# Six hand-off semaphores given an initial count of one by their owning engine, with the waits on them renumbered, in a two-layer adjacency GRU kernel

A Trainium2 kernel in raw Bass, reviewed for correctness before it was run.

## The reference

~~~python
import numpy as np
import jax
import jax.numpy as jnp
def _softmax(x, axis=-1):
    return jax.nn.softmax(x, axis=axis)
def _gelu(x):
    return jax.nn.gelu(x, approximate=True)
def _silu(x):
    return jax.nn.silu(x)
def _sigmoid(x):
    return jax.nn.sigmoid(x)
def _layernorm(x, axis=-1, eps=1e-05):
    m = jnp.mean(x, axis=axis, keepdims=True)
    v = jnp.var(x, axis=axis, keepdims=True)
    return (x - m) / jnp.sqrt(v + eps)
def _scatter_add(tgt, idx, src, axis=0):
    return tgt.at[idx].add(src)
def _segment_sum(src, seg, n):
    return jax.ops.segment_sum(src, seg, n)
kernel_name = 'mk_adj_preln_d1_adj_r2_b6136f'
def setup_inputs(seed: int=0):
    np.random.seed(seed)
    _w = jnp.asarray
    def _rec_inputs():
        import jax
        import jax.numpy as jnp
        _gk = jax.random.key(seed)
        x = 0.0002141 + 1 * jax.random.normal(jax.random.fold_in(_gk, 1), (8192, 64), jnp.float32)
        _w = (1.0 + jnp.arange(8192, dtype=jnp.float32)) ** (-0.5)
        _w = _w / _w.mean()
        _pij = jnp.clip(0.000976562 * _w[:, None] * _w[None, :], 0.0, 1.0)
        _a = jax.random.uniform(jax.random.fold_in(_gk, 2), (8192, 8192)) < _pij
        _a = jnp.logical_or(_a, jnp.eye(8192, dtype=bool))
        _af = _a.astype(jnp.float32)
        _af = _af * jax.random.uniform(jax.random.fold_in(_gk, 3), (8192, 8192), jnp.float32, 0.05, 1)
        adj = _af
        return (x, adj)
    x, adj = _rec_inputs()
    def _L0_gnn_setup():
        import jax, jax.numpy as jnp
        import numpy as np
        N, D = (6144, 64)
        def _ggc(x, adj, W, wih, whh, bih, bhh):
            m = adj @ (x @ W)
            gi = m @ wih.T + bih
            gh = x @ whh.T + bhh
            i_r, i_z, i_n = jnp.split(gi, 3, axis=-1)
            h_r, h_z, h_n = jnp.split(gh, 3, axis=-1)
            r = jax.nn.sigmoid(i_r + h_r)
            z = jax.nn.sigmoid(i_z + h_z)
            n = jnp.tanh(i_n + r * h_n)
            return (1.0 - z) * n + z * x
        key = jax.random.key(seed)
        ks = jax.random.split(key, 8)
        s = 1.0 / np.sqrt(D)
        return {'x': jax.random.normal(ks[0], (N, D), jnp.float32), 'adj': jax.random.uniform(ks[1], (N, N), jnp.float32), 'W1': jax.random.normal(ks[2], (D, D), jnp.float32) * s, 'wih1': jax.random.normal(ks[3], (3 * D, D), jnp.float32) * s, 'whh1': jax.random.normal(ks[4], (3 * D, D), jnp.float32) * s, 'bih1': jnp.zeros((3 * D,), jnp.float32), 'bhh1': jnp.zeros((3 * D,), jnp.float32), 'W2': jax.random.normal(ks[5], (D, D), jnp.float32) * s, 'wih2': jax.random.normal(ks[6], (3 * D, D), jnp.float32) * s, 'whh2': jax.random.normal(ks[7], (3 * D, D), jnp.float32) * s, 'bih2': jnp.zeros((3 * D,), jnp.float32), 'bhh2': jnp.zeros((3 * D,), jnp.float32)}
    _L0_gnn_all = _L0_gnn_setup()
    _L0_gnn_in = {k: v for k, v in _L0_gnn_all.items() if k in ('W1', 'wih1', 'whh1', 'bih1', 'bhh1', 'W2', 'wih2', 'whh2', 'bih2', 'bhh2')}
    del _L0_gnn_all
    return {'x': x, 'adj': adj, 'L0_gnn_W1': _L0_gnn_in['W1'], 'L0_gnn_wih1': _L0_gnn_in['wih1'], 'L0_gnn_whh1': _L0_gnn_in['whh1'], 'L0_gnn_bih1': _L0_gnn_in['bih1'], 'L0_gnn_bhh1': _L0_gnn_in['bhh1'], 'L0_gnn_W2': _L0_gnn_in['W2'], 'L0_gnn_wih2': _L0_gnn_in['wih2'], 'L0_gnn_whh2': _L0_gnn_in['whh2'], 'L0_gnn_bih2': _L0_gnn_in['bih2'], 'L0_gnn_bhh2': _L0_gnn_in['bhh2']}
def reference(x, adj, L0_gnn_W1, L0_gnn_wih1, L0_gnn_whh1, L0_gnn_bih1, L0_gnn_bhh1, L0_gnn_W2, L0_gnn_wih2, L0_gnn_whh2, L0_gnn_bih2, L0_gnn_bhh2):
    import jax
    import jax.numpy as jnp
    def _L0_gnn_ref(x, adj, W1, wih1, whh1, bih1, bhh1, W2, wih2, whh2, bih2, bhh2):
        import jax, jax.numpy as jnp
        import numpy as np
        N, D = (6144, 64)
        def _ggc(x, adj, W, wih, whh, bih, bhh):
            m = adj @ (x @ W)
            gi = m @ wih.T + bih
            gh = x @ whh.T + bhh
            i_r, i_z, i_n = jnp.split(gi, 3, axis=-1)
            h_r, h_z, h_n = jnp.split(gh, 3, axis=-1)
            r = jax.nn.sigmoid(i_r + h_r)
            z = jax.nn.sigmoid(i_z + h_z)
            n = jnp.tanh(i_n + r * h_n)
            return (1.0 - z) * n + z * x
        h = jax.nn.relu(_ggc(x, adj, W1, wih1, whh1, bih1, bhh1))
        return jax.nn.relu(_ggc(h, adj, W2, wih2, whh2, bih2, bhh2))
    h = jnp.maximum(_layernorm(x, axis=-1), 0.0)
    x = x + _L0_gnn_ref(h, adj, L0_gnn_W1, L0_gnn_wih1, L0_gnn_whh1, L0_gnn_bih1, L0_gnn_bhh1, L0_gnn_W2, L0_gnn_wih2, L0_gnn_whh2, L0_gnn_bih2, L0_gnn_bhh2)
    return x
_drawn_inputs = setup_inputs
def setup_inputs(seed=0):
    import zlib
    import numpy as np
    out = dict(_drawn_inputs(seed))
    spreads = {'L0_gnn_bih1': (0.0, 0.328),
     'L0_gnn_bhh1': (0.0, 0.573),
     'L0_gnn_bih2': (0.0, 0.33),
     'L0_gnn_bhh2': (0.0, 0.543)}
    factors = {}
    for name, (base, spread) in spreads.items():
        noise = np.random.default_rng([zlib.crc32(name.encode()), seed]).standard_normal(out[name].shape)
        drawn = base * np.exp(spread * noise) if base else spread * noise
        out[name] = jnp.asarray(drawn.astype(out[name].dtype))
    for name, factor in factors.items():
        out[name] = (out[name] * factor).astype(out[name].dtype)
    return out
~~~

## The kernel before

This version passed the check below.

~~~python
import concourse.bass as bass
from concourse import mybir
from contextlib import ExitStack
def adjacency_gru_two_layers(nc: bass.Bass, adj: bass.AP, x: bass.AP, consts: bass.AP, out: bass.AP):
    fp32, bf16 = mybir.dt.float32, mybir.dt.bfloat16
    ALU, ACT, AX = mybir.AluOpType, mybir.ActivationFunctionType, mybir.AxisListType
    N, D = 8192, 64
    P = 128
    BLK = 512
    NB = N // BLK
    C = BLK // P
    FAR = NB - 2
    RING = FAR // 2
    STAGES = 2
    TILES = NB * NB
    PAIRS = FAR // 2
    Q = 4
    BQ = NB // Q
    EPS = 1e-5
    Y2, Y1 = slice(0, D), slice(D, 2 * D)
    LO, HI = slice(0, D), slice(D, 2 * D)
    WG = [slice(0, 256), slice(256, 512)]
    BIAS = [slice(512, 768), slice(768, 1024)]
    BHH = [slice(1024, 1152), slice(1152, 1280)]
    W = [slice(1280, 1344), slice(1344, 1408)]
    IDENT = slice(1408, 1536)
    ctx = ExitStack()
    with ctx:
        def sb(name, shape, dt=fp32):
            return ctx.enter_context(nc.sbuf_tensor(name, shape, dt))
        def pb(name, shape):
            return ctx.enter_context(nc.psum_tensor(name, shape, fp32))
        def sem(name):
            return ctx.enter_context(nc.semaphore(name))
        cst = sb("cst", [P, 1536])
        eps = sb("eps", [P, 1])
        zeros = sb("zeros", [P, BLK], bf16)
        y = sb("y", [P, NB, C, 2 * D])
        feat = sb("feat", [P, NB, BLK])
        h_tok = sb("h_tok", [P, NB * C, D])
        ring = sb("ring", [P, RING, C, BLK])
        near = sb("near", [P, 2, C, BLK])
        diag = sb("diag", [P, C, BLK])
        stage = sb("stage", [P, STAGES, C, 2 * D])
        cat = sb("cat", [P, BLK])
        m_sum = sb("m_sum", [P, BLK])
        m_up = sb("m_up", [P, BLK])
        m_diag_up = sb("m_diag_up", [P, BLK])
        gates = sb("gates", [P, C, 256])
        rz = sb("rz", [P, C, 2 * D])
        n_pre = sb("n_pre", [P, C, D])
        n_gate = sb("n_gate", [P, C, D])
        h_mix = sb("h_mix", [P, C, D])
        h_new = sb("h_new", [P, C, D])
        hT_new = sb("hT_new", [D, BLK])
        y2_new = sb("y2_new", [P, C, D])
        x_blk = sb("x_blk", [P, C, D])
        ln_stat = sb("ln_stat", [P, Q, 3, BQ * C])
        ln_sq = diag[:, :, :].rearrange("p c (k d) -> p (c k) d", d=D)
        acc_low = pb("acc_low", [P, BLK])
        acc_up = pb("acc_up", [P, BLK])
        acc_a = pb("acc_a", [P, BLK])
        acc_b = pb("acc_b", [P, BLK])
        g_ps = pb("g_ps", [P, C, 256])
        t_ps = pb("t_ps", [P, BLK])
        y_ps = pb("y_ps", [P, C, D])
        consts_in = sem("consts_in")
        x_in = [sem(f"x_in{k}") for k in range(Q)]
        zeros_set = sem("zeros_set")
        eps_set = sem("eps_set")
        x_squared = sem("x_squared")
        x_centred = sem("x_centred")
        squares_summed = sem("squares_summed")
        std_ready = sem("std_ready")
        h0_ready = sem("h0_ready")
        h0_transposed = sem("h0_transposed")
        h0T_copied = sem("h0T_copied")
        y1_multiplied = sem("y1_multiplied")
        y1_copied = sem("y1_copied")
        ring_in = [sem(f"ring_in{k}") for k in range(RING)]
        near_in = sem("near_in")
        diag_in = sem("diag_in")
        stage_ready = sem("stage_ready")
        tile_done = sem("tile_done")
        up_read = sem("up_read")
        low_read = sem("low_read")
        up_moved = sem("up_moved")
        low_moved = sem("low_moved")
        diag_moved = sem("diag_moved")
        cat_h = sem("cat_h")
        cat_m = sem("cat_m")
        gates_done = sem("gates_done")
        gates_ready = sem("gates_ready")
        rz_ready = sem("rz_ready")
        n_pre_ready = sem("n_pre_ready")
        n_ready = sem("n_ready")
        h_new_ready = sem("h_new_ready")
        hT_done = sem("hT_done")
        hT_ready = sem("hT_ready")
        h_kept = sem("h_kept")
        y2_done = sem("y2_done")
        y2_new_ready = sem("y2_new_ready")
        y2_ready = sem("y2_ready")
        diag_m2_done = sem("diag_m2_done")
        near_m2_done = sem("near_m2_done")
        diag_m2_moved = sem("diag_m2_moved")
        near_m2_moved = sem("near_m2_moved")
        held_read = sem("held_read")
        x_blk_in = sem("x_blk_in")
        x_blk_used = sem("x_blk_used")
        out_ready = sem("out_ready")
        out_written = sem("out_written")
        dve_step = sem("dve_step")
        sp_passed = sem("sp_passed")
        pool_passed = sem("pool_passed")
        dve_passed = sem("dve_passed")
        block = ctx.enter_context(nc.Block())
        def within(v, low, high):
            if isinstance(v, int):
                return v
            return nc.s_assert_within(v, low, high, skip_runtime_bounds_check_because="the branch taken bounds it")
        @block.sync
        def _(sp):
            sp.dma_start(h_tok[:, 0:BQ * C, :], x[:, 0:BQ * C, :]).then_inc(x_in[0], 16)
            sp.dma_start(cst[:, :], consts).then_inc(consts_in, 16)
            for k in range(1, Q):
                part = slice(k * BQ * C, (k + 1) * BQ * C)
                sp.dma_start(h_tok[:, part, :], x[:, part, :]).then_inc(x_in[k], 16)
            for q in range(RING):
                sp.dma_start(ring[:, q], adj[0, q]).then_inc(ring_in[q], 16)
            with sp.Fori(0, NB) as t:
                for q in range(FAR):
                    if q == RING:
                        slot = sp.snap(t & 1)
                        sp.wait_ge(held_read, t)
                        sp.sem_inc(sp_passed, 1)
                        sp.dma_start(near[:, slot], adj[t, NB - 1]).then_inc(near_in, 16)
                        sp.dma_start(diag[:, :, :], adj[t, NB - 2]).then_inc(diag_in, 16)
                    done = sp.snap(NB * t + q + 1)
                    if q < RING:
                        sp.wait_ge(tile_done, done)
                        sp.sem_inc(sp_passed, 1)
                        sp.dma_start(ring[:, q], adj[t, q + RING]).then_inc(ring_in[q], 16)
                    else:
                        with sp.If(t < NB - 1):
                            row = sp.snap(within(t + 1, 1, NB - 1))
                            sp.wait_ge(tile_done, done)
                            sp.sem_inc(sp_passed, 1)
                            sp.dma_start(ring[:, q - RING], adj[row, q - RING]).then_inc(ring_in[q - RING], 16)
                        with sp.Else():
                            sp.wait_ge(tile_done, done)
                            sp.sem_inc(sp_passed, 1)
                            sp.dma_start(ring[:, q - RING], adj[0, q - RING]).then_inc(ring_in[q - RING], 16)
            def load_again(j, q, done, least=0):
                s = q % RING
                row_a = sp.snap(within(FAR - j, 0, NB - 1))
                if least > q:
                    sp.wait_ge(tile_done, done)
                    sp.sem_inc(sp_passed, 1)
                    sp.dma_start(ring[:, s], adj[row_a, q]).then_inc(ring_in[s], 16)
                    return
                def row_b():
                    row = sp.snap(within(j, 0, q))
                    col = sp.snap(within(q - j, 0, q))
                    sp.wait_ge(tile_done, done)
                    sp.sem_inc(sp_passed, 1)
                    sp.dma_start(ring[:, s], adj[row, col]).then_inc(ring_in[s], 16)
                if q >= PAIRS - 1:
                    row_b()
                    return
                with sp.If(j > q):
                    sp.wait_ge(tile_done, done)
                    sp.sem_inc(sp_passed, 1)
                    sp.dma_start(ring[:, s], adj[row_a, q]).then_inc(ring_in[s], 16)
                with sp.Else():
                    row_b()
            with sp.Fori(0, PAIRS) as j:
                for q in range(FAR):
                    done = sp.snap(TILES + FAR * j + q + 1)
                    if q < RING:
                        load_again(j, q + RING, done)
                    else:
                        with sp.If(j < PAIRS - 1):
                            load_again(within(j + 1, 1, PAIRS - 1), q - RING, done, 1)
                        with sp.Else():
                            sp.wait_ge(tile_done, done)
                            sp.sem_inc(sp_passed, 1)
                            sp.dma_start(ring[:, q - RING], adj[PAIRS, q - RING]).then_inc(ring_in[q - RING], 16)
        @block.gpsimd
        def _(pool):
            def stage_first(s, t, need):
                b = s % STAGES
                if s == NB - 2:
                    g, split = t + 1, NB - 1
                elif s == NB - 1:
                    g, split = t, None
                else:
                    g, split = t + 2 + s, NB - 2 - s
                if split is None or isinstance(t, int):
                    g = g if isinstance(g, int) else pool.snap(g)
                    need()
                    pool.tensor_copy(stage[:, b, :, Y1], y[:, g, :, Y1]).then_inc(stage_ready, 1)
                    return
                with pool.If(t < split):
                    gu = pool.snap(within(g, 0, NB - 1))
                    need()
                    pool.tensor_copy(stage[:, b, :, Y1], y[:, gu, :, Y1]).then_inc(stage_ready, 1)
                with pool.Else():
                    gl = pool.snap(within(g - NB, 0, NB - 1))
                    need()
                    pool.tensor_copy(stage[:, b, :, :], y[:, gl, :, :]).then_inc(stage_ready, 1)
            def stage_again(s, j, need, least=0):
                b = s % STAGES
                if least > s:
                    ga = pool.snap(within(NB - j + s, 0, NB - 1))
                    need()
                    pool.tensor_copy(stage[:, b, :, Y2], y[:, ga, :, Y2]).then_inc(stage_ready, 1)
                    return
                if s >= PAIRS - 1:
                    need()
                    pool.tensor_copy(stage[:, b, :, Y2], y[:, s + 2, :, Y2]).then_inc(stage_ready, 1)
                    return
                with pool.If(j > s):
                    ga = pool.snap(within(NB - j + s, 0, NB - 1))
                    need()
                    pool.tensor_copy(stage[:, b, :, Y2], y[:, ga, :, Y2]).then_inc(stage_ready, 1)
                with pool.Else():
                    need()
                    pool.tensor_copy(stage[:, b, :, Y2], y[:, s + 2, :, Y2]).then_inc(stage_ready, 1)
            def keep_h(row, count):
                at = pool.snap(row * C) if not isinstance(row, int) else row * C
                pool.wait_ge(hT_ready, count)
                pool.sem_inc(pool_passed, 1)
                pool.tensor_copy(feat[LO, row], hT_new[:, :])
                pool.tensor_copy(h_tok[:, bass.ds(at, C), :], h_new[:, :, :]).then_inc(h_kept, 1)
            def cat_hidden(row, count):
                pool.wait_ge(gates_done, count)
                pool.sem_inc(pool_passed, 1)
                pool.tensor_copy(cat[LO, :], feat[LO, row]).then_inc(cat_h, 1)
            pool.memset(eps[:, :], EPS).then_inc(eps_set, 1)
            pool.memset(zeros[:, :], 0.0).then_inc(zeros_set, 1)
            pool.wait_ge(y1_copied, NB)
            for s in range(STAGES):
                stage_first(s, 0, lambda: None)
            with pool.Fori(0, NB) as t:
                for s in range(NB):
                    n = s + STAGES
                    done = pool.snap(NB * t + s + 1)
                    def need():
                        pool.wait_ge(tile_done, done)
                        pool.sem_inc(pool_passed, 1)
                    if n == FAR - 1:
                        pool.wait_ge(y2_ready, t)
                        pool.sem_inc(pool_passed, 1)
                    if n < NB:
                        stage_first(n, t, need)
                    else:
                        with pool.If(t < NB - 1):
                            stage_first(n - NB, within(t + 1, 1, NB - 1), need)
                    if s == FAR - 4:
                        with pool.If(t >= 1):
                            keep_h(pool.snap(within(t - 1, 0, NB - 2)), t)
                    if s == FAR - 2:
                        cat_hidden(t, t)
            keep_h(NB - 1, NB)
            pool.wait_ge(h_kept, NB)
            cat_hidden(NB - 1, NB)
            pool.wait_ge(tile_done, TILES)
            for s in range(STAGES):
                pool.tensor_copy(stage[:, s, :, Y2], y[:, s + 2, :, Y2]).then_inc(stage_ready, 1)
            with pool.Fori(0, PAIRS) as j:
                for s in range(FAR):
                    n = s + STAGES
                    done = pool.snap(TILES + FAR * j + s + 1)
                    def need():
                        pool.wait_ge(tile_done, done)
                        pool.sem_inc(pool_passed, 1)
                    if n < FAR:
                        if n == FAR - 1:
                            pool.wait_ge(y2_ready, NB)
                        stage_again(n, j, need)
                    else:
                        with pool.If(j < PAIRS - 1):
                            stage_again(n - FAR, within(j + 1, 1, PAIRS - 1), need, 1)
                        with pool.Else():
                            need()
                            pool.tensor_copy(stage[:, n - FAR, :, Y2], y[:, PAIRS + 2 + n - FAR, :, Y2])\
                                .then_inc(stage_ready, 1)
                    if s == 2:
                        with pool.If(j >= 1):
                            cat_hidden(pool.snap(within(j - 1, 0, PAIRS - 1)), NB + 2 * j)
                    if s == 9:
                        cat_hidden(pool.snap(within(FAR - j, PAIRS, FAR)), NB + 1 + 2 * j)
            first = TILES + FAR * PAIRS
            for s in range(STAGES, PAIRS):
                pool.wait_ge(tile_done, first + s - STAGES + 1)
                pool.tensor_copy(stage[:, s % STAGES, :, Y2], y[:, PAIRS + 2 + s, :, Y2]).then_inc(stage_ready, 1)
                if s == 4:
                    cat_hidden(PAIRS - 1, NB + 2 * PAIRS)
            cat_hidden(PAIRS, NB + 1 + 2 * PAIRS)
        @block.tensor
        def _(pe):
            def halves(acc, st, cols, tile, first=False):
                for c in range(C):
                    half = (LO, HI)[c % 2]
                    last = pe.matmul(acc[half, :], st[:, c, cols], tile[:, c, :], start=first and c < 2, stop=True,
                                     skip_group_check=True)
                return last
            def full(acc, st, tile):
                for c in range(C):
                    last = pe.matmul(acc[:, :], st[:, c, :], tile[:, c, :], start=False, stop=True,
                                     skip_group_check=True)
                return last
            def clear(acc):
                pe.matmul(acc[:, :], zeros[:, 0:P], zeros[:, :], start=True, stop=True)
            def gate_products(layer, count):
                pe.wait_ge(cat_h, count)
                pe.wait_ge(cat_m, count)
                for c in range(C):
                    last = pe.matmul(g_ps[:, c, :], cat[:, c * P:(c + 1) * P], cst[:, WG[layer]], start=True,
                                     stop=True)
                last.then_inc(gates_done, 1)
            def transpose_h(count):
                pe.wait_ge(h_new_ready, count)
                for c in range(C):
                    last = pe.matmul(t_ps[LO, c * P:(c + 1) * P], h_new[:, c, :], cst[:, IDENT], start=True, stop=True)
                last.then_inc(hT_done, 1)
            def new_y2(count):
                pe.wait_ge(hT_ready, count)
                for c in range(C):
                    last = pe.matmul(y_ps[:, c, :], hT_new[:, c * P:(c + 1) * P], cst[LO, W[1]], start=True,
                                     stop=True)
                last.then_inc(y2_done, 1)
            def held_diag(count):
                pe.wait_ge(y2_new_ready, count)
                halves(acc_b, y2_new, slice(0, D), diag, first=True).then_inc(diag_m2_done, 1)
            def held_near(parity):
                halves(acc_a, y2_new, slice(0, D), near[:, parity], first=True).then_inc(near_m2_done, 1)
            pe.wait_ge(consts_in, 16)
            t_banks, y_banks = (t_ps, acc_low), (y_ps, acc_up[:, 0:C * D].rearrange("p (c d) -> p c d", d=D))
            def transpose_h0(b):
                pe.wait_ge(h0_ready, b // BQ + 1)
                for c in range(C):
                    last = pe.matmul(t_banks[b % 2][LO, c * P:(c + 1) * P], h_tok[:, b * C + c, :], cst[:, IDENT], start=True, stop=True)
                last.then_inc(h0_transposed, 1)
            transpose_h0(0)
            for b in range(NB):
                if b + 1 < NB:
                    if b >= 1:
                        pe.wait_ge(h0T_copied, b)
                    transpose_h0(b + 1)
                pe.wait_ge(h0T_copied, b + 1)
                if b >= 2:
                    pe.wait_ge(y1_copied, b - 1)
                for c in range(C):
                    last = pe.matmul(y_banks[b % 2][:, c, :], feat[LO, b, c * P:(c + 1) * P], cst[LO, W[0]],
                                     start=True, stop=True)
                last.then_inc(y1_multiplied, 1)
            pe.wait_ge(zeros_set, 1)
            pe.wait_ge(y1_copied, NB)
            def held_work(q, t, parity, layer_count):
                if q == 0:
                    gate_products(0, layer_count)
                elif q == 4:
                    transpose_h(layer_count)
                elif q == 5:
                    new_y2(layer_count)
                elif q == 6:
                    held_diag(layer_count)
            with pe.Fori(0, NB // 2) as u:
                for parity in range(2):
                    t = pe.snap(2 * u + parity)
                    pe.wait_ge(up_read, t)
                    clear(acc_up)
                    pe.wait_ge(low_read, t)
                    clear(acc_low)
                    for q in range(FAR):
                        s, slot = q % STAGES, ring[:, q % RING]
                        pe.wait_ge(stage_ready, NB * t + q + 1)
                        pe.wait_ge(ring_in[q % RING], 32 * t + 16 * (q // RING + 1))
                        with pe.If(t < NB - 2 - q):
                            halves(acc_up, stage[:, s], Y1, slot).then_inc(tile_done, 1)
                        with pe.Else():
                            full(acc_low, stage[:, s], slot).then_inc(tile_done, 1)
                        if q in (0, 4, 5, 6):
                            if parity:
                                held_work(q, t, parity, t)
                            else:
                                with pe.If(u >= 1):
                                    held_work(q, t, parity, t)
                        if q == 6:
                            with pe.If(u >= 1):
                                held_near(parity)
                    pe.wait_ge(stage_ready, NB * t + NB - 1)
                    pe.wait_ge(near_in, 16 * t + 16)
                    with pe.If(t < NB - 1):
                        halves(acc_up, stage[:, 0], Y1, near[:, parity]).then_inc(tile_done, 1)
                    with pe.Else():
                        full(acc_low, stage[:, 0], near[:, parity]).then_inc(tile_done, 1)
                    pe.wait_ge(stage_ready, NB * t + NB)
                    pe.wait_ge(diag_in, 16 * t + 16)
                    pe.wait_ge(held_read, t)
                    halves(acc_a, stage[:, 1], Y1, diag, first=True).then_inc(tile_done, 1)
            for q in (0, 4, 5, 6):
                held_work(q, NB, 0, NB)
            held_near(0)
            def row_products(q, n_items, uses):
                pe.wait_ge(stage_ready, n_items)
                pe.wait_ge(ring_in[q % RING], uses)
            gate_products(1, NB + 1)
            with pe.Fori(0, PAIRS) as j:
                for acc, free in ((acc_up, up_read), (acc_low, low_read)):
                    pe.wait_ge(free, NB + j)
                    clear(acc)
                for q in range(FAR):
                    row_products(q, TILES + FAR * j + q + 1, 32 * NB + 32 * j + 16 * (q // RING + 1))
                    if q >= PAIRS - 1:
                        halves(acc_up, stage[:, q % STAGES], Y2, ring[:, q % RING]).then_inc(tile_done, 1)
                    else:
                        with pe.If(j > q):
                            halves(acc_low, stage[:, q % STAGES], Y2, ring[:, q % RING]).then_inc(tile_done, 1)
                        with pe.Else():
                            halves(acc_up, stage[:, q % STAGES], Y2, ring[:, q % RING]).then_inc(tile_done, 1)
                    if q == 0:
                        with pe.If(j >= 1):
                            gate_products(1, NB + 2 * j)
                    if q == 6:
                        with pe.If(j >= 1):
                            gate_products(1, NB + 1 + 2 * j)
            pe.wait_ge(up_read, NB + PAIRS)
            clear(acc_up)
            for q in range(PAIRS):
                row_products(q, TILES + FAR * PAIRS + q + 1, 32 * NB + 32 * PAIRS + 16)
                halves(acc_up, stage[:, q % STAGES], Y2, ring[:, q % RING]).then_inc(tile_done, 1)
                if q == 0:
                    gate_products(1, NB + 2 * PAIRS)
                if q == 4:
                    gate_products(1, NB + 1 + 2 * PAIRS)
            gate_products(1, NB + 2 + 2 * PAIRS)
        @block.scalar
        def _(act):
            def copy_h0T(b):
                act.wait_ge(h0_transposed, b + 1)
                act.activation(feat[LO, b], (t_ps, acc_low)[b % 2][LO, :], ACT.Copy).then_inc(h0T_copied, 1)
            def copy_y1(b):
                act.wait_ge(y1_multiplied, b + 1)
                src = y_ps if b % 2 == 0 else acc_up[:, 0:C * D].rearrange("p (c d) -> p c d", d=D)
                act.activation(y[:, b, :, Y1], src[:, :, :], ACT.Copy).then_inc(y1_copied, 1)
            act.wait_ge(eps_set, 1)
            for k in range(Q):
                part = slice(k * BQ * C, (k + 1) * BQ * C)
                act.wait_ge(x_centred, k + 1)
                act.activation(ln_sq[:, (k % 2) * BQ * C:(k % 2 + 1) * BQ * C, :], h_tok[:, part, :],
                               ACT.Square).then_inc(x_squared, 1)
                act.wait_ge(squares_summed, k + 1)
                act.activation(ln_stat[:, k, 2, :], ln_stat[:, k, 2, :], ACT.Sqrt, bias=eps[:, :], scale=1.0 / D)\
                    .then_inc(std_ready, 1)
                if k >= 1:
                    for b in range((k - 1) * BQ, k * BQ):
                        copy_h0T(b)
                        copy_y1(b)
            for b in range((Q - 1) * BQ, NB):
                copy_h0T(b)
                copy_y1(b)
            def gate_functions(count):
                act.wait_ge(gates_ready, count)
                act.activation(rz[:, :, :], gates[:, :, 0:2 * D], ACT.Sigmoid).then_inc(rz_ready, 1)
                act.wait_ge(n_pre_ready, count)
                act.activation(n_gate[:, :, :], n_pre[:, :, :], ACT.Tanh).then_inc(n_ready, 1)
            with act.Fori(0, NB) as t:
                act.wait_ge(tile_done, NB * t + NB - 1)
                act.activation(m_up[HI, :], acc_up[LO, :], ACT.Copy).then_inc(up_moved, 1)
                act.activation(feat[HI, t], acc_low[LO, :], ACT.Copy).then_inc(low_moved, 1)
                act.wait_ge(tile_done, NB * t + NB)
                act.activation(m_diag_up[HI, :], acc_a[LO, :], ACT.Copy).then_inc(diag_moved, 1)
                gate_functions(t + 1)
                act.wait_ge(h_kept, t)
                act.wait_ge(hT_done, t + 1)
                act.activation(hT_new[:, :], t_ps[LO, :], ACT.Copy).then_inc(hT_ready, 1)
                act.wait_ge(diag_m2_done, t + 1)
                act.activation(m_up[HI, :], acc_b[LO, :], ACT.Copy).then_inc(diag_m2_moved, 1)
                with act.If(t >= 1):
                    act.wait_ge(near_m2_done, t)
                    act.activation(m_diag_up[HI, :], acc_a[LO, :], ACT.Copy).then_inc(near_m2_moved, 1)
            def finish_row(row, count, order):
                at = row * C if isinstance(row, int) else act.snap(row * C)
                act.wait_ge(x_blk_used, order)
                act.dma_start(x_blk[:, :, :], x[:, bass.ds(at, C), :]).then_inc(x_blk_in, 16)
                gate_functions(count)
                act.wait_ge(out_ready, order + 1)
                act.dma_start(out[:, bass.ds(at, C), :], h_new[:, :, :]).then_inc(out_written, 16)
            finish_row(NB - 1, NB + 1, 0)
            with act.Fori(0, PAIRS) as j:
                act.wait_ge(tile_done, TILES + FAR * j + FAR)
                act.activation(m_up[HI, :], acc_low[LO, :], ACT.Copy).then_inc(low_moved, 1)
                act.activation(m_diag_up[HI, :], acc_up[LO, :], ACT.Copy).then_inc(up_moved, 1)
                finish_row(act.snap(within(FAR - j, PAIRS, FAR)), NB + 2 + 2 * j, 2 * j + 1)
                finish_row(j, NB + 3 + 2 * j, 2 * j + 2)
            act.wait_ge(tile_done, TILES + FAR * PAIRS + PAIRS)
            act.activation(m_diag_up[HI, :], acc_up[LO, :], ACT.Copy).then_inc(up_moved, 1)
            finish_row(PAIRS, NB + 2 + 2 * PAIRS, 2 * PAIRS + 1)
            act.wait_ge(out_written, 16 * NB)
        @block.vector
        def _(dve):
            class Chain:
                n = 0
            def step(ins):
                Chain.n += 1
                ins.then_inc(dve_step, 1)
                dve.wait_ge(dve_step, Chain.n)
            def new_chain():
                Chain.n = 0
                dve.sem_clear(dve_step)
            for k in range(Q):
                part = h_tok[:, k * BQ * C:(k + 1) * BQ * C, :]
                mean, rstd, var = (ln_stat[:, k, r, :] for r in range(3))
                dve.wait_ge(x_in[k], 16)
                step(dve.tensor_reduce(mean, part, AX.X, ALU.add))
                step(dve.tensor_scalar(mean, mean, 1.0 / D, None, ALU.mult))
                dve.tensor_tensor(part, part, mean.unsqueeze(2).to_broadcast([P, BQ * C, D]), ALU.subtract)\
                    .then_inc(x_centred, 1)
                dve.wait_ge(x_squared, k + 1)
                dve.tensor_reduce(var, ln_sq[:, (k % 2) * BQ * C:(k % 2 + 1) * BQ * C, :], AX.X, ALU.add)\
                    .then_inc(squares_summed, 1)
                dve.wait_ge(std_ready, k + 1)
                step(dve.reciprocal(rstd, var))
                dve.scalar_tensor_tensor(out=part, in0=part, scalar=0.0,
                                         in1=rstd.unsqueeze(2).to_broadcast([P, BQ * C, D]),
                                         op0=ALU.max, op1=ALU.mult).then_inc(h0_ready, 1)
            dve.wait_ge(consts_in, 16)
            for layer in range(2):
                rz_bias = cst[:, BIAS[layer].start:BIAS[layer].start + 2 * D]
                step(dve.tensor_tensor(rz_bias, rz_bias, cst[:, BHH[layer]], ALU.add))
            def new_state(layer, row, count):
                at = row * C if isinstance(row, int) else dve.snap(row * C)
                h = h_tok[:, bass.ds(at, C), :]
                dve.wait_ge(gates_done, count)
                dve.tensor_tensor(gates[:, :, :], g_ps[:, :, :],
                                  cst[:, BIAS[layer]].unsqueeze(1).to_broadcast([P, C, 256]), ALU.add)\
                    .then_inc(gates_ready, 1)
                dve.wait_ge(rz_ready, count)
                step(dve.tensor_tensor(n_pre[:, :, :], rz[:, :, 0:D], gates[:, :, 3 * D:4 * D], ALU.mult))
                dve.tensor_tensor(n_pre[:, :, :], n_pre[:, :, :], gates[:, :, 2 * D:3 * D], ALU.add)\
                    .then_inc(n_pre_ready, 1)
                dve.wait_ge(n_ready, count)
                step(dve.tensor_tensor(h_mix[:, :, :], h, n_gate[:, :, :], ALU.subtract))
                step(dve.tensor_tensor(h_mix[:, :, :], h_mix[:, :, :], rz[:, :, D:2 * D], ALU.mult))
                step(dve.tensor_tensor(h_mix[:, :, :], h_mix[:, :, :], n_gate[:, :, :], ALU.add))
            def add_held(acc, up, moved, count, row):
                dve.wait_ge(moved, count)
                step(dve.tensor_tensor(m_sum[HI, :], acc[HI, :], up[HI, :], ALU.add))
                return dve.tensor_tensor(feat[HI, row], m_sum[HI, :], feat[HI, row], ALU.add)
            with dve.Fori(0, NB) as t:
                new_chain()
                dve.wait_ge(up_moved, t + 1)
                ins = dve.tensor_tensor(m_sum[HI, :], acc_up[HI, :], m_up[HI, :], ALU.add)
                ins.then_inc(up_read, 1)
                dve.wait_ge(up_read, t + 1)
                dve.wait_ge(low_moved, t + 1)
                ins = dve.tensor_tensor(m_sum[HI, :], acc_low[HI, :], m_sum[HI, :], ALU.add)
                ins.then_inc(low_read, 1)
                dve.wait_ge(low_read, t + 1)
                dve.wait_ge(diag_moved, t + 1)
                step(dve.tensor_tensor(m_sum[HI, :], acc_a[HI, :], m_sum[HI, :], ALU.add))
                dve.wait_ge(gates_done, t)
                dve.tensor_tensor(cat[HI, :], m_sum[HI, :], m_diag_up[HI, :], ALU.add).then_inc(cat_m, 1)
                new_state(0, t, t + 1)
                dve.wait_ge(h_kept, t)
                dve.tensor_scalar(h_new[:, :, :], h_mix[:, :, :], 0.0, None, ALU.max).then_inc(h_new_ready, 1)
                dve.wait_ge(y2_done, t + 1)
                dve.tensor_copy(y2_new[:, :, :], y_ps[:, :, :]).then_inc(y2_new_ready, 1)
                dve.tensor_copy(y[:, t, :, Y2], y_ps[:, :, :]).then_inc(y2_ready, 1)
                step(add_held(acc_b, m_up, diag_m2_moved, t + 1, t))
                with dve.If(t >= 1):
                    add_held(acc_a, m_diag_up, near_m2_moved, t, dve.snap(within(t - 1, 0, NB - 2)))\
                        .then_inc(held_read, 1)
                with dve.Else():
                    dve.sem_inc(held_read, 1)
                dve.wait_ge(held_read, t + 1)
            def finish_row(row, count, order):
                dve.wait_ge(cat_m, count)
                new_state(1, row, count)
                if not (isinstance(order, int) and order == 0):
                    dve.wait_ge(out_written, 16 * order)
                dve.wait_ge(x_blk_in, 16 * order + 16)
                ins = dve.scalar_tensor_tensor(out=h_new[:, :, :], in0=h_mix[:, :, :], scalar=0.0,
                                               in1=x_blk[:, :, :], op0=ALU.max, op1=ALU.add)
                ins.then_inc(out_ready, 1)
                dve.wait_ge(out_ready, order + 1)
                dve.sem_inc(x_blk_used, 1)
            new_chain()
            dve.tensor_copy(cat[HI, :], feat[HI, NB - 1]).then_inc(cat_m, 1)
            finish_row(NB - 1, NB + 1, 0)
            with dve.Fori(0, PAIRS) as j:
                new_chain()
                row_a = dve.snap(within(FAR - j, PAIRS, FAR))
                dve.wait_ge(low_moved, NB + 1 + j)
                dve.tensor_tensor(m_sum[HI, :], acc_low[HI, :], m_up[HI, :], ALU.add).then_inc(low_read, 1)
                dve.wait_ge(low_read, NB + 1 + j)
                dve.sem_inc(dve_passed, 1)
                dve.tensor_tensor(cat[HI, :], m_sum[HI, :], feat[HI, row_a], ALU.add).then_inc(cat_m, 1)
                dve.wait_ge(cat_m, NB + 2 + 2 * j)
                dve.wait_ge(up_moved, NB + 1 + j)
                dve.tensor_tensor(m_sum[HI, :], acc_up[HI, :], m_diag_up[HI, :], ALU.add).then_inc(up_read, 1)
                dve.wait_ge(up_read, NB + 1 + j)
                finish_row(row_a, NB + 2 + 2 * j, 2 * j + 1)
                dve.tensor_tensor(cat[HI, :], m_sum[HI, :], feat[HI, j], ALU.add).then_inc(cat_m, 1)
                finish_row(j, NB + 3 + 2 * j, 2 * j + 2)
            new_chain()
            dve.wait_ge(up_moved, NB + 1 + PAIRS)
            step(dve.tensor_tensor(m_sum[HI, :], acc_up[HI, :], m_diag_up[HI, :], ALU.add))
            dve.tensor_tensor(cat[HI, :], m_sum[HI, :], feat[HI, PAIRS], ALU.add).then_inc(cat_m, 1)
            finish_row(PAIRS, NB + 2 + 2 * PAIRS, 2 * PAIRS + 1)
def kernel(**inputs):
    import numpy as np
    import concourse.bacc as bacc
    from concourse.bass_utils import run_bass_kernel_spmd
    N, D, P, BLK = 8192, 64, 128, 512
    NB, C = N // BLK, BLK // P
    a = {k: np.asarray(v) for k, v in inputs.items()}
    adj = a["adj"].reshape(NB, BLK, NB, C, P)
    adj_tiles = np.empty((NB, NB, P, C, BLK), adj.dtype)
    for i in range(NB):
        order = [(i + 2 + s) % NB for s in range(NB)]
        adj_tiles[i] = adj[i][:, order].transpose(1, 3, 2, 0)
    x_tok = np.ascontiguousarray(a["x"].reshape(NB * C, P, D).transpose(1, 0, 2))
    consts = np.zeros((P, 1536), np.float32)
    for layer in range(2):
        name = "L0_gnn_%s" + str(layer + 1)
        whh, wih = a[name % "whh"].T, a[name % "wih"].T
        at = 256 * layer
        consts[0:D, at:at + 2 * D] = whh[:, 0:2 * D]
        consts[D:P, at:at + 2 * D] = wih[:, 0:2 * D]
        consts[D:P, at + 2 * D:at + 3 * D] = wih[:, 2 * D:]
        consts[0:D, at + 3 * D:at + 4 * D] = whh[:, 2 * D:]
        at = 512 + 256 * layer
        consts[:, at:at + 3 * D] = a[name % "bih"]
        consts[:, at + 3 * D:at + 4 * D] = a[name % "bhh"][2 * D:]
        consts[:, 1024 + 128 * layer:1024 + 128 * (layer + 1)] = a[name % "bhh"][0:2 * D]
        consts[0:D, 1280 + D * layer:1280 + D * (layer + 1)] = a[name % "W"]
    consts[:, 1408:1536] = np.eye(P, dtype=np.float32)
    nc = bacc.Bacc("TRN2", target_bir_lowering=False, num_devices=1)
    arrays = {"adj_tiles": adj_tiles, "x_tok": x_tok, "consts": consts}
    args = [nc.dram_tensor(k, v.shape, mybir.dt.from_np(v.dtype), kind="ExternalInput").ap() for k, v in arrays.items()]
    args.append(nc.dram_tensor("out_tok", (P, NB * C, D), mybir.dt.float32, kind="ExternalOutput").ap())
    adjacency_gru_two_layers(nc, *args)
    got = run_bass_kernel_spmd(nc, [arrays], core_ids=[0]).results[0]["out_tok"]
    return np.ascontiguousarray(got.transpose(1, 0, 2)).reshape(N, D)
~~~

## The change

Six semaphores are concerned: `h_kept`, `gates_done`, `up_read`, `low_read` and `held_read`, which say that a buffer or bank is free again, and `y2_ready`, which says that a block's `Y2` half of `y` is written. On the first trip of the main loop their consumers used to wait for a count of zero. The change lets the engine that increments each semaphore add one at the start of its stream and raises every wait on it by one, so that no loop-driven wait asks for zero. The data flow, tile order and arithmetic stay as they were.

~~~diff
--- before.py
+++ after.py
@@ -113,8 +113,9 @@
         dve_step = sem("dve_step")
         sp_passed = sem("sp_passed")
         pool_passed = sem("pool_passed")
         dve_passed = sem("dve_passed")
+        from_one = {"pool": [h_kept], "pe": [gates_done], "dve": [up_read, low_read, held_read, y2_ready]}
         block = ctx.enter_context(nc.Block())
         def within(v, low, high):
             if isinstance(v, int):
                 return v
@@ -131,9 +132,9 @@
             with sp.Fori(0, NB) as t:
                 for q in range(FAR):
                     if q == RING:
                         slot = sp.snap(t & 1)
-                        sp.wait_ge(held_read, t)
+                        sp.wait_ge(held_read, t + 1)
                         sp.sem_inc(sp_passed, 1)
                         sp.dma_start(near[:, slot], adj[t, NB - 1]).then_inc(near_in, 16)
                         sp.dma_start(diag[:, :, :], adj[t, NB - 2]).then_inc(diag_in, 16)
                     done = sp.snap(NB * t + q + 1)
@@ -233,11 +234,13 @@
                 pool.sem_inc(pool_passed, 1)
                 pool.tensor_copy(feat[LO, row], hT_new[:, :])
                 pool.tensor_copy(h_tok[:, bass.ds(at, C), :], h_new[:, :, :]).then_inc(h_kept, 1)
             def cat_hidden(row, count):
-                pool.wait_ge(gates_done, count)
+                pool.wait_ge(gates_done, count + 1)
                 pool.sem_inc(pool_passed, 1)
                 pool.tensor_copy(cat[LO, :], feat[LO, row]).then_inc(cat_h, 1)
+            for s in from_one["pool"]:
+                pool.sem_inc(s, 1)
             pool.memset(eps[:, :], EPS).then_inc(eps_set, 1)
             pool.memset(zeros[:, :], 0.0).then_inc(zeros_set, 1)
             pool.wait_ge(y1_copied, NB)
             for s in range(STAGES):
@@ -249,9 +252,9 @@
                     def need():
                         pool.wait_ge(tile_done, done)
                         pool.sem_inc(pool_passed, 1)
                     if n == FAR - 1:
-                        pool.wait_ge(y2_ready, t)
+                        pool.wait_ge(y2_ready, t + 1)
                         pool.sem_inc(pool_passed, 1)
                     if n < NB:
                         stage_first(n, t, need)
                     else:
@@ -262,9 +265,9 @@
                             keep_h(pool.snap(within(t - 1, 0, NB - 2)), t)
                     if s == FAR - 2:
                         cat_hidden(t, t)
             keep_h(NB - 1, NB)
-            pool.wait_ge(h_kept, NB)
+            pool.wait_ge(h_kept, NB + 1)
             cat_hidden(NB - 1, NB)
             pool.wait_ge(tile_done, TILES)
             for s in range(STAGES):
                 pool.tensor_copy(stage[:, s, :, Y2], y[:, s + 2, :, Y2]).then_inc(stage_ready, 1)
@@ -276,9 +279,9 @@
                         pool.wait_ge(tile_done, done)
                         pool.sem_inc(pool_passed, 1)
                     if n < FAR:
                         if n == FAR - 1:
-                            pool.wait_ge(y2_ready, NB)
+                            pool.wait_ge(y2_ready, NB + 1)
                         stage_again(n, j, need)
                     else:
                         with pool.If(j < PAIRS - 1):
                             stage_again(n - FAR, within(j + 1, 1, PAIRS - 1), need, 1)
@@ -335,8 +338,10 @@
                 pe.wait_ge(y2_new_ready, count)
                 halves(acc_b, y2_new, slice(0, D), diag, first=True).then_inc(diag_m2_done, 1)
             def held_near(parity):
                 halves(acc_a, y2_new, slice(0, D), near[:, parity], first=True).then_inc(near_m2_done, 1)
+            for s in from_one["pe"]:
+                pe.sem_inc(s, 1)
             pe.wait_ge(consts_in, 16)
             t_banks, y_banks = (t_ps, acc_low), (y_ps, acc_up[:, 0:C * D].rearrange("p (c d) -> p c d", d=D))
             def transpose_h0(b):
                 pe.wait_ge(h0_ready, b // BQ + 1)
@@ -369,11 +374,11 @@
                     held_diag(layer_count)
             with pe.Fori(0, NB // 2) as u:
                 for parity in range(2):
                     t = pe.snap(2 * u + parity)
-                    pe.wait_ge(up_read, t)
+                    pe.wait_ge(up_read, t + 1)
                     clear(acc_up)
-                    pe.wait_ge(low_read, t)
+                    pe.wait_ge(low_read, t + 1)
                     clear(acc_low)
                     for q in range(FAR):
                         s, slot = q % STAGES, ring[:, q % RING]
                         pe.wait_ge(stage_ready, NB * t + q + 1)
@@ -398,9 +403,9 @@
                     with pe.Else():
                         full(acc_low, stage[:, 0], near[:, parity]).then_inc(tile_done, 1)
                     pe.wait_ge(stage_ready, NB * t + NB)
                     pe.wait_ge(diag_in, 16 * t + 16)
-                    pe.wait_ge(held_read, t)
+                    pe.wait_ge(held_read, t + 1)
                     halves(acc_a, stage[:, 1], Y1, diag, first=True).then_inc(tile_done, 1)
             for q in (0, 4, 5, 6):
                 held_work(q, NB, 0, NB)
             held_near(0)
@@ -409,9 +414,9 @@
                 pe.wait_ge(ring_in[q % RING], uses)
             gate_products(1, NB + 1)
             with pe.Fori(0, PAIRS) as j:
                 for acc, free in ((acc_up, up_read), (acc_low, low_read)):
-                    pe.wait_ge(free, NB + j)
+                    pe.wait_ge(free, NB + j + 1)
                     clear(acc)
                 for q in range(FAR):
                     row_products(q, TILES + FAR * j + q + 1, 32 * NB + 32 * j + 16 * (q // RING + 1))
                     if q >= PAIRS - 1:
@@ -426,9 +431,9 @@
                             gate_products(1, NB + 2 * j)
                     if q == 6:
                         with pe.If(j >= 1):
                             gate_products(1, NB + 1 + 2 * j)
-            pe.wait_ge(up_read, NB + PAIRS)
+            pe.wait_ge(up_read, NB + PAIRS + 1)
             clear(acc_up)
             for q in range(PAIRS):
                 row_products(q, TILES + FAR * PAIRS + q + 1, 32 * NB + 32 * PAIRS + 16)
                 halves(acc_up, stage[:, q % STAGES], Y2, ring[:, q % RING]).then_inc(tile_done, 1)
@@ -473,9 +478,9 @@
                 act.activation(feat[HI, t], acc_low[LO, :], ACT.Copy).then_inc(low_moved, 1)
                 act.wait_ge(tile_done, NB * t + NB)
                 act.activation(m_diag_up[HI, :], acc_a[LO, :], ACT.Copy).then_inc(diag_moved, 1)
                 gate_functions(t + 1)
-                act.wait_ge(h_kept, t)
+                act.wait_ge(h_kept, t + 1)
                 act.wait_ge(hT_done, t + 1)
                 act.activation(hT_new[:, :], t_ps[LO, :], ACT.Copy).then_inc(hT_ready, 1)
                 act.wait_ge(diag_m2_done, t + 1)
                 act.activation(m_up[HI, :], acc_b[LO, :], ACT.Copy).then_inc(diag_m2_moved, 1)
@@ -510,8 +515,10 @@
                 dve.wait_ge(dve_step, Chain.n)
             def new_chain():
                 Chain.n = 0
                 dve.sem_clear(dve_step)
+            for s in from_one["dve"]:
+                dve.sem_inc(s, 1)
             for k in range(Q):
                 part = h_tok[:, k * BQ * C:(k + 1) * BQ * C, :]
                 mean, rstd, var = (ln_stat[:, k, r, :] for r in range(3))
                 dve.wait_ge(x_in[k], 16)
@@ -533,9 +540,9 @@
                 step(dve.tensor_tensor(rz_bias, rz_bias, cst[:, BHH[layer]], ALU.add))
             def new_state(layer, row, count):
                 at = row * C if isinstance(row, int) else dve.snap(row * C)
                 h = h_tok[:, bass.ds(at, C), :]
-                dve.wait_ge(gates_done, count)
+                dve.wait_ge(gates_done, count + 1)
                 dve.tensor_tensor(gates[:, :, :], g_ps[:, :, :],
                                   cst[:, BIAS[layer]].unsqueeze(1).to_broadcast([P, C, 256]), ALU.add)\
                     .then_inc(gates_ready, 1)
                 dve.wait_ge(rz_ready, count)
@@ -554,19 +561,19 @@
                 new_chain()
                 dve.wait_ge(up_moved, t + 1)
                 ins = dve.tensor_tensor(m_sum[HI, :], acc_up[HI, :], m_up[HI, :], ALU.add)
                 ins.then_inc(up_read, 1)
-                dve.wait_ge(up_read, t + 1)
+                dve.wait_ge(up_read, t + 2)
                 dve.wait_ge(low_moved, t + 1)
                 ins = dve.tensor_tensor(m_sum[HI, :], acc_low[HI, :], m_sum[HI, :], ALU.add)
                 ins.then_inc(low_read, 1)
-                dve.wait_ge(low_read, t + 1)
+                dve.wait_ge(low_read, t + 2)
                 dve.wait_ge(diag_moved, t + 1)
                 step(dve.tensor_tensor(m_sum[HI, :], acc_a[HI, :], m_sum[HI, :], ALU.add))
-                dve.wait_ge(gates_done, t)
+                dve.wait_ge(gates_done, t + 1)
                 dve.tensor_tensor(cat[HI, :], m_sum[HI, :], m_diag_up[HI, :], ALU.add).then_inc(cat_m, 1)
                 new_state(0, t, t + 1)
-                dve.wait_ge(h_kept, t)
+                dve.wait_ge(h_kept, t + 1)
                 dve.tensor_scalar(h_new[:, :, :], h_mix[:, :, :], 0.0, None, ALU.max).then_inc(h_new_ready, 1)
                 dve.wait_ge(y2_done, t + 1)
                 dve.tensor_copy(y2_new[:, :, :], y_ps[:, :, :]).then_inc(y2_new_ready, 1)
                 dve.tensor_copy(y[:, t, :, Y2], y_ps[:, :, :]).then_inc(y2_ready, 1)
@@ -575,9 +582,9 @@
                     add_held(acc_a, m_diag_up, near_m2_moved, t, dve.snap(within(t - 1, 0, NB - 2)))\
                         .then_inc(held_read, 1)
                 with dve.Else():
                     dve.sem_inc(held_read, 1)
-                dve.wait_ge(held_read, t + 1)
+                dve.wait_ge(held_read, t + 2)
             def finish_row(row, count, order):
                 dve.wait_ge(cat_m, count)
                 new_state(1, row, count)
                 if not (isinstance(order, int) and order == 0):
@@ -595,15 +602,15 @@
                 new_chain()
                 row_a = dve.snap(within(FAR - j, PAIRS, FAR))
                 dve.wait_ge(low_moved, NB + 1 + j)
                 dve.tensor_tensor(m_sum[HI, :], acc_low[HI, :], m_up[HI, :], ALU.add).then_inc(low_read, 1)
-                dve.wait_ge(low_read, NB + 1 + j)
+                dve.wait_ge(low_read, NB + 2 + j)
                 dve.sem_inc(dve_passed, 1)
                 dve.tensor_tensor(cat[HI, :], m_sum[HI, :], feat[HI, row_a], ALU.add).then_inc(cat_m, 1)
                 dve.wait_ge(cat_m, NB + 2 + 2 * j)
                 dve.wait_ge(up_moved, NB + 1 + j)
                 dve.tensor_tensor(m_sum[HI, :], acc_up[HI, :], m_diag_up[HI, :], ALU.add).then_inc(up_read, 1)
-                dve.wait_ge(up_read, NB + 1 + j)
+                dve.wait_ge(up_read, NB + 2 + j)
                 finish_row(row_a, NB + 2 + 2 * j, 2 * j + 1)
                 dve.tensor_tensor(cat[HI, :], m_sum[HI, :], feat[HI, j], ALU.add).then_inc(cat_m, 1)
                 finish_row(j, NB + 3 + 2 * j, 2 * j + 2)
             new_chain()
~~~

## The check

The check is the build for the chip, then a run in the instruction-level simulator with its race detector on. The run must end, and the outputs must be finite and agree with the reference within bounds. The ways it can end:

A. it passes
B. a data race: two accesses to the same memory (SBUF, PSUM or DRAM) that nothing orders, a PSUM bank conflict among them
C. a semaphore race: a wait that different increments can meet, or an increment or clear that is not ordered with a wait and can change what the wait sees
D. deadlock or hang: instructions wait on each other for ever, whether the build finds the cycle, the simulator stops, or the run times out
E. NaN or inf turns up in an output or on the way
F. wrong values: finite, but they differ from the reference by more than the check allows
G. a read of memory that was never written or still holds another tile's data, or an access out of bounds
H. the build refuses the kernel: no space, an operand or instruction that the hardware rules do not allow, or a check of the builder such as low-precision accumulation
I. the chip stops the program with an error

## The review, before the run

The change touches only counts. The questions are whether every wait on the six semaphores moved, whether each has one incrementing engine, and whether the new increment can reorder or block anything.

**Waits left behind.** An unmoved wait would be one trip too weak and would open a data race unless another wait already gives the same order; one moved on a wrong semaphore could hang.
- `h_kept`: Pool `NB + 1`, ScalarE `t + 1`, VectorE `t + 1`. These are all its waits.
- `gates_done`: Pool in `cat_hidden` (`count + 1`), VectorE in `new_state` (`count + 1`) and before the `cat[HI, :]` write (`t + 1`).
- `y2_ready`: Pool `t + 1`, and `NB + 1` in the second pass.
- `up_read`: TensorE `t + 1`, `NB + j + 1`, `NB + PAIRS + 1`; VectorE `t + 2`, `NB + 2 + j`.
- `low_read`: TensorE `t + 1`, `NB + j + 1`; VectorE `t + 2`, `NB + 2 + j`.
- `held_read`: SP `t + 1`, TensorE `t + 1`, VectorE `t + 2`.

The wait in `keep_h` is on `hT_ready`, which gets no seed, and is rightly unchanged. So are `cat_h`, `cat_m`, `hT_done` and `gates_ready`.

**Counts, with NB = 16 and PAIRS = 7.**
- `up_read` is 1 after the seed, 17 after the first loop and 24 after the second. The last clear waits for `16 + 7 + 1 = 24`.
- `low_read` also ends at 24. TensorE's largest wait on it is `16 + 6 + 1 = 23`.
- `held_read` gains one per trip through `If` or `Else`, reaching 17. VectorE's last wait is `15 + 2 = 17`.
- `h_kept` gains 15 in the loop and one from `keep_h(NB - 1, NB)`, giving 17, which `NB + 1` needs.
- `gates_done` gains 16 in layer one and 1 + 14 + 1 = 16 in layer two, reaching 33. The last `new_state` has count `NB + 2 + 14 = 32` and waits for 33.
- `y2_ready` reaches 17, which the second pass needs.

**Which increment meets a wait.** Each semaphore is seeded by the engine that makes all its other increments: Pool for `h_kept`, TensorE for `gates_done`, VectorE for the other four. The seed is a sequencer operation ahead of every engine instruction in that stream, so it comes before any completion increment. No increment from a second engine can stand in for it.

The opposite order, a completion increment followed by an unwaited `sem_inc`, would be doubtful. Only `held_read` mixes the kinds later. There the `Else` branch's `dve.sem_inc(held_read, 1)` runs at t = 0, and `dve.wait_ge(held_read, t + 2)` closes the trip before any `add_held` increment on it. At t = 0 the values are seed 1, `Else` 2, wait 2.

**Running ahead.** SP's wait at trip t needs t + 1. The next increment needs near and diag data loaded after that wait, so it cannot come early. The same cycle holds for `h_kept` through `hT_ready`, and for `gates_done` through `cat_h` and `cat_m`.

**Deadlock.** All three seed loops stand before the first wait of their stream. Pool seeds ahead of `pool.memset(eps...)`, TensorE ahead of `pe.wait_ge(consts_in, 16)`, VectorE ahead of the `x_in` waits. No seed depends on another engine.

**Buffers and banks.** `acc_up` and `acc_low` are still cleared only after VectorE's read of the previous trip. `acc_a`, `near` and `diag` still wait for the previous trip's held sums. `cat`, `hT_new` and `h_new` keep their orderings, since each shifted wait names the same producer instruction.

**Build and Python.** `from_one` is defined before the block. The loop variable `s` is not captured by an inner function that relies on it; `stage_first` and `stage_again` take their own. The new `t + 1` and `t + 2` expressions resemble those already used in waits. No shape, dtype, tile or PSUM allocation changed.

**Least trusted place.** `held_read` mixes the seed, a branch-dependent `sem_inc` and a completion increment, with waits on three engines. The numbers above close it. TensorE's first use of `sem_inc` comes second; it is the same operation that SP, Pool and VectorE already issue.

Numerics are identical to the version before.

A 0.92, B 0.015, C 0.03, D 0.015, E 0.002, F 0.005, G 0.003, H 0.008, I 0.002

Forecast: A

## The result

The version passed the check.

## Which parts matter

Each of these was run through the same check:

- the change without its part at lines 253 to 280 (from `pool.wait_ge(y2_ready, t)`) of the kernel before: failed with a data race ("RaceCondition: Single-core race (core 0) / READ(y) without proper synchronization with prior op WRITE(y) which is DVE instruction #39, but this READ is only synchronized with DVE instructions through #38. / Prior Instruction I-2972 : DVE TensorCopy out=[dt.float32@y_set:R[DVE_tmp_2977][[8192, 128], [128, 4], [1, 64]]] in=[dt.float32@y_ps_set:[[256, 128], [1, 256]]]  update:S[y2_ready]++1")
- the change without its part at lines 339 to 402 (from `pe.wait_ge(consts_in, 16)`) of the kernel before: deadlocked ("DeadlockException: Deadlock detected! / simulate(): machine quiescent with 7 timeline(s) still parked — deadlock: /   core 0 I-1179: parked on SemWait { wait: SyncWait { sync_type: semaphore, id: 134, ant_name: Some("gates_done"), wait_mode: sem_ge_reg, wait_value: None, wait_reg: Some("Pool_tmp_1121") }, receive_overhead_ns: 8 }")
- the change without its part at lines 562 to 605 (from `dve.wait_ge(low_read, t + 1)`) of the kernel before: failed with a data race ("RaceCondition: Single-core race (core 0) / READ(m_sum) without proper synchronization with prior op WRITE(m_sum) which is DVE instruction #28, but this READ is only synchronized with DVE instructions through #27. / Prior Instruction I-2938 : DVE TensorTensor wait:S[low_moved]>=R[DVE_tmp_2930] out=[dt.float32@m_sum_set+32768:[[512, 64], [1, 512]]] in=[dt.float32@acc_low_set+32768:[[512, 64], [1, 512]], dt.float32@m_sum_set+32768:[[512, 64], [1, 512]]] op=AluOpType.add  update:S[low_read]++1")

## Why

The change keeps a single identity. Each of the six semaphores carries one extra count, added by the engine that makes all its other increments, and each wait on it asks for one more. Every moved wait therefore still names the same producer instruction. Three runs with a part left out break that identity from different sides.

**A wait left unshifted in Pool's stream.** At t = 1, `stage_first(13, 1, need)` has split `NB - 2 - s` = 1. It takes the `Else` branch and copies both halves of `y[:, 0]`. The order on VectorE's Y2 write is `pool.wait_ge(y2_ready, t + 1)`, that is 2: the seed plus trip 0's copy. With the old `t` the wait is 1, and the seed alone meets it.

The tool names VectorE instruction #39. Layer norm has 24 vector instructions and the biases 2. In trip 0, the copy to `y[:, t, :, Y2]` is the thirteenth, so it is #39. The copy to `y2_new` is #38. Pool does have that order: `held_diag` at q == 6 of trip 1 waits on `y2_new_ready`, and `need()` waits for tile 28, which comes later on TensorE. That explains "only synchronized with DVE instructions through #38".

**A wait left unshifted in VectorE's stream.** In trip 0, `dve.wait_ge(low_read, t + 2)` asks for 2. The old `t + 1` is met by the seed. The next `m_sum` read then loses its order on #28, which by the same count is trip 0's `acc_low` addition. `up_read` still had its `t + 2` and covers #27, as the message says. The Trainium skill's page "VectorE: DVE Perf Modes" states that a vector instruction does not safely read the output of the one just before it without a semaphore, so program order on VectorE is no substitute.

**The seed left out in TensorE's stream.** In Pool's trip 0, `cat_hidden(t, t)` stands at s == 12 and waits for `gates_done` to reach 1. The first real increment comes from `gate_products(0, layer_count)` at q == 0 of TensorE's trip 1, and that waits for `cat_h` to reach 1, which only this `cat_hidden` supplies.

TensorE does not get that far. Pool has staged 15 items when it parks, and TensorE needs the sixteenth at `pe.wait_ge(stage_ready, NB * t + NB)` in trip 0. Pool thus waits on TensorE, which waits on Pool. The tool shows the parked `gates_done` wait on a Pool register; TensorE's parking place is counted from the code.

**Totals.** `gates_done` ends at 1 + 16 + 16 = 33, and the last `new_state` asks for 32 + 1. `up_read` ends at 24, and the last clear asks for `NB + PAIRS + 1` = 24. `held_read` and `y2_ready` end at 17, which the largest wait on each asks for.

**Seed order.** Each seed loop precedes the first wait of its stream, so no seed can be blocked. A seed from a different engine was not run.

**Not settled.** Each part left out held several edits. The Pool run does not test `h_kept` at `NB + 1`, nor `y2_ready` at `NB + 1` in the second pass. The TensorE run stopped in trip 0, before its weakened `up_read`, `low_read` and `held_read` waits could matter.

No run above isolates SP's `held_read` wait, which keeps the `diag` load behind `held_diag`, or ScalarE's `h_kept` wait. For these the argument is code reading only. The version before also passed, so the runs show no fault that the seeds repair.

## On a chip

The seeds count from the semaphores' starting values, and the code clears only `dve_step`; nothing shown says what the other semaphores hold when a chip starts this kernel. PSUM reuse also rests on these counts, and the Trainium skill's page "PSUM — Partial Sum Buffer" says that colliding accesses to one bank and quadrant raise an error and spoil data, which no chip run here has tested.

## The review in hindsight

The review was right, and the step that decided it was the semaphore-by-semaphore list under "Waits left behind", joined to the totals with NB = 16 and PAIRS = 7. Its statement that an unmoved wait "would be one trip too weak and would open a data race" is what the Pool and VectorE runs show, on `y` and on `m_sum`.

Its deadlock paragraph checked that no seed can be blocked. It did not work out what happens when a seed is missing; the TensorE run shows a hang with the `gates_done` wait of `cat_hidden` parked, a dependency the review only touched with "for `gates_done` through `cat_h` and `cat_m`".

It put least trust in `held_read`. None of the failing runs named that semaphore, so they neither support nor refute that choice. The conclusion did not depend on it.

## What to carry to other kernels

When a semaphore is given an initial count, list every wait on it in every engine's stream, including an engine's waits on its own increments. A wait left at its old value is met one increment early and no longer orders its last producer, which showed up here as a data race in two runs. Raised waits without the seed can close a cycle on the first trip, so check that each seed stands before the first wait of its stream and that the final totals reach the largest waits.
